# A change to a kernel

A Trainium2 kernel in Tile for eight cores. Each change is traced through the code before it is run; then its result is given, and at the end why.

## The inputs

From the reference program:

~~~python
kernel_name = 'mk_adj_resnorm_d4_adj_r2_a24ce0'
~~~

The reference program's inputs, by name, type and shape, before any split over the cores:

~~~text
x: bfloat16 [2048, 128]
adj: bfloat16 [2048, 2048]
L0_gnn_kernel: bfloat16 [128, 128]
L0_gnn_bias: bfloat16 [128]
L1_gnn_weight: bfloat16 [128, 128]
L2_gnn_W_self: bfloat16 [128, 128]
L2_gnn_W_neigh: bfloat16 [128, 128]
L3_gnn_msg_w: bfloat16 [128, 256]
L3_gnn_msg_b: bfloat16 [128]
L3_gnn_upd_w: bfloat16 [128, 256]
L3_gnn_upd_b: bfloat16 [128]
L3_gnn_ln_w: bfloat16 [128]
L3_gnn_ln_b: bfloat16 [128]
~~~

## The kernel

This version passes the check below. Parts that the changes do not touch are left out, as marked.

~~~python
import random
import concourse.bass as bass
import concourse.tile as tile
from concourse import mybir
BF = mybir.dt.bfloat16
F16 = mybir.dt.float16
F32 = mybir.dt.float32
I32 = mybir.dt.int32
ALU = mybir.AluOpType
ACTF = mybir.ActivationFunctionType
ENG = mybir.EngineType
GROUP = [list(range(8))]
EVEN = float(1 << 24)
CAP = 208
def input_shard_spec():
    return {}
class Sched:
    LAT = {"PE": 0.20, "ACT": 0.16, "DVE": 0.13, "POOL": 0.15, "SP": 0.0, "NET": 0.0, "ALL": 0.1}
    FILL_END = 30.0
    LG = 300
    KIND = "PAADDADAPDDDPDDP"
    SEED, SPREAD = 43125, 5.0
    BIAS = {"ACT": 0.5, "POOL": 1}
    def __init__(self, banks, make_tile):
        self.ops = []
        self.banks = {c: list(ts) for c, ts in banks.items()}
        self.make_tile = make_tile
        self.B = {}
        self.at = {}
    def given(self, name, time):
        self.at[name] = time
    def op(self, eng, fn, r="", w="", prio=0, alloc=None, free="", after=0.0):
        alts = eng if isinstance(eng, list) else [eng]
        self.ops.append(dict(alts=alts, fn=fn, r=r.split(), w=w.split(), prio=prio, alloc=alloc,
                             free=free.split(), after=after, seq=len(self.ops), users=[]))
    def run(self):
        LAT = self.LAT
        ops = self.ops
        at = dict(self.at)
        at = {k: (v, "NET") for k, v in at.items()}
        writer = {}
        for o in ops:
# ... lines 43 to 48 left out
        for o in reversed(ops):
            for n in o["r"]:
                if n in writer:
                    writer[n]["users"].append(o)
        rng = random.Random(self.SEED)
        for o in ops:
            o["eff"] = o["prio"] + self.SPREAD * rng.uniform(-1.0, 1.0) * (o["prio"] >= 200)
        moved = True
        while moved:
            moved = False
            for o in reversed(ops):
                e = min([o["eff"]] + [u["eff"] for u in o["users"]])
# ... lines 61 to 71 left out
        while todo:
            cands = []
            for o in todo:
                rt = o["after"]
                ok = True
                for n in o["r"]:
                    if n not in at:
                        ok = False
                        break
                    e, g = at[n]
# ... lines 82 to 84 left out
                if o["alloc"]:
# ... lines 86 to 88 left out
                    rt = max(rt, min(freeb[c])[0] + 0.2)
                cands.append((rt, o))
            best = None
            for g in ("PE", "ACT", "DVE", "POOL", "SP", "NET", "ALL"):
# ... lines 93 to 141 left out
        def make(o):
            if o["alloc"] and o["seq"] not in made:
                made.add(o["seq"])
                self.B[o["alloc"][1]] = self.make_tile(o["tag"])
        pes = [o for _, _, g, o in order if g == "PE"]
# ... lines 147 to 163 left out
def kernel(tc, ins, outs):
    nc = tc.nc
    out = outs[0]
    V, S, G, T = nc.vector, nc.scalar, nc.gpsimd, nc.tensor
    E_ = {"DVE": V, "POOL": G}
    with tc.sbuf_pool(name="sb", bufs=1) as sb, tc.sbuf_pool(name="fb", bufs=1) as fb, \
            tc.psum_pool(name="ps", bufs=1) as ps, \
            tc.manual_schedule(engines={ENG.PE, ENG.Activation, ENG.DVE, ENG.Pool, ENG.SP}):
        adj_v = ins["adj"].rearrange("(p h r) j -> p h r j", h=2, r=8)
        x_b = ins["x"].rearrange("(p b) d -> p b d", b=16)
        W = {}
        def load(name, shape, src, eng=nc.sync, dt=BF):
            W[name] = sb.tile(shape, dt, name="w_" + name)
            eng.dma_start(out=W[name][:], in_=src)
        def row(k):
            return ins[k].rearrange("(a f) -> a f", a=1)
        for k in ("b0", "ub"):
            W[k] = sb.tile([128, 128], BF, name="w_" + k)
# ... lines 182 to 184 left out
        load("x1", [128, 8, 128], x_b[:, 8:16, :], nc.scalar)
        pid, pid_v, pid_g = nc.sync.partition_id(), nc.vector.partition_id(), nc.gpsimd.partition_id()
        nc.scalar.dma_start(out=W["b0"][0:1, :], in_=row("L0_gnn_bias"))
        for h in range(2):
            load("a%d" % h, [128, 2048], adj_v[:, h, bass.ds(pid, 1), :].rearrange("p a j -> p (a j)"))
# ... lines 190 to 193 left out
        load("uw", [128, 256], ins["L3_gnn_upd_w"][:, :])
        nc.sync.dma_start(out=W["ub"][0:1, :], in_=row("L3_gnn_upd_b"))
        load("mb", [128, 128], row("L3_gnn_msg_b").broadcast_to([128, 128]))
        load("lw", [128, 128], row("L3_gnn_ln_w").broadcast_to([128, 128]))
        load("lb", [128, 128], row("L3_gnn_ln_b").broadcast_to([128, 128]))
        def const(name, val):
            t = sb.tile([128, 128], BF, name=name)
            V.memset(t[:], val)
            return t
        zeros = const("zeros", 0.0)
        onesf = const("onesf", 1.0)
        halves = const("halves", 0.5)
        sixes = const("sixes", 6.0)
        o32 = sb.tile([128, 128], F32, name="o32")
        V.memset(o32[:], 1.0)
        def fill_where(name, src, pattern, base, mult, op, fill, dt=BF):
            t = sb.tile([128, 128], dt, name=name)
            G.affine_select(out=t[:], in_=src, pattern=pattern, compare_op=op, fill=fill, base=base,
                            channel_multiplier=mult)
            return t
        ident = fill_where("ident", onesf[:], [[-1, 128]], 0, 1, ALU.is_equal, 0.0)
        first = fill_where("first", onesf[:], [[0, 128]], 0, 1, ALU.is_equal, 0.0)
        S.preload_act_table(ACTF.Abs_reciprocal_sqrt)
        warm = ps.tile([128, 512], F32, name="warm", tag="y1")
        def filler(n, bank):
            dst = warm if bank is None else bank
            for _ in range(n):
                T.matmul(dst[:, 0:128], zeros[:], zeros[:], start=True, stop=True)
        filler(2, None)
        ident32 = fill_where("ident32", o32[:], [[-1, 128]], 0, 1, ALU.is_equal, 0.0, F32)
        tri1s = fill_where("tri1s", onesf[:], [[1, 128]], 0, -1, ALU.is_gt, 0.0)
        trih = fill_where("trih", halves[:], [[1, 128]], 0, -1, ALU.is_ge, 0.0)
        trihs = fill_where("trihs", halves[:], [[1, 128]], 0, -1, ALU.is_gt, 0.0)
        trin = fill_where("trin", zeros[:], [[-1, 128]], 0, 1, ALU.is_gt, -1.0)
        sub1 = fill_where("sub1", zeros[:], [[1, 128]], -1, -1, ALU.not_equal, -1.0)
        iotaI = sb.tile([128, 384], I32, name="iotaI")
        G.iota(iotaI[:], pattern=[[1, 384]], base=0, channel_multiplier=0)
        cmat = sb.tile([128, 128], BF, name="cmat")
        V.tensor_scalar(cmat[:], ident[:], -1.0 / 128, None, ALU.add)
        tri2 = sb.tile([128, 128], BF, name="tri2")
        V.scalar_tensor_tensor(tri2[:], tri1s[:], 2.0, ident[:], ALU.mult, ALU.add)
        ntri2 = sb.tile([128, 128], BF, name="ntri2")
        V.tensor_scalar(ntri2[:], tri2[:], -1.0, None, ALU.mult)
        diff = sb.tile([128, 128], BF, name="diff")
        V.tensor_tensor(diff[:], sub1[:], ident[:], ALU.add)
        iotaA = sb.tile([128, CAP], F16, name="iotaA")
        V.tensor_copy(iotaA[:], iotaI[:, 0:CAP])
        iotaB = sb.tile([128, CAP], F16, name="iotaB")
        V.tensor_scalar(iotaB[:], iotaI[:, 384 - CAP:384], -1.0, 383.0, ALU.mult, ALU.add)
        iotaA4 = sb.tile([128, CAP], F16, name="iotaA4")
        V.tensor_scalar(iotaA4[:], iotaA[:], 4.0, 2.0, ALU.mult, ALU.add)
        iotaB4 = sb.tile([128, CAP], F16, name="iotaB4")
        V.tensor_scalar(iotaB4[:], iotaB[:], 4.0, 2.0, ALU.mult, ALU.add)
        iota1 = sb.tile([128, 384], F16, name="iota1")
        V.tensor_scalar(iota1[:], iotaI[:], 2.0, 1.0, ALU.mult, ALU.add)
        eps = sb.tile([128, 3], F32, name="eps")
        V.memset(eps[:, 0:1], 1e-5)
        V.memset(eps[:, 1:2], 1e-6)
        V.memset(eps[:, 2:3], 768.0)
        half = sb.tile([128, 1], F32, name="half")
        V.memset(half[:], -0.5)
        aggd = [sb.tile([128, 128], F32, name="aggd%d" % h) for h in range(2)]
        for h in range(2):
            G.memset(aggd[h][:], 0.0)
        tiles = {}
        def tl(name, shape, dt=BF):
            tiles[name] = sb.tile(shape, dt, name=name)
            return tiles[name]
        gz = [[tl("g%d%d" % (l, h), [128, 8, 128]) for h in range(2)] for l in range(4)]
        sc = Sched({"a": ["a%d" % i for i in range(6)], "y0": ["y0"], "y1": ["y1"]},
                   lambda tag: ps.tile([128, 512], F32, name="bk_" + tag, tag=tag))
        B, op = sc.B, sc.op
        sc.filler = filler
        def bbf(name, n):
            return B[name][:].bitcast(BF)[:, 0:n]
        for n, t in (("K", 2.0), ("x0", 3.4), ("x1", 4.3), ("a0", 5.83), ("a1", 7.15), ("b0", 7.0), ("W1", 7.1),
                     ("Wn", 7.3), ("Ws", 7.5), ("mw", 7.7), ("uw", 7.9), ("ub", 8.1), ("mb", 9.0), ("lw", 10.0),
                     ("lb", 10.0)):
            sc.given(n, t)
        def copy(g, dst, src):
            if g == "ACT":
                S.copy(dst, src)
            else:
                E_[g].tensor_copy(dst, src)
        def scaled(g, dst, src, k):
            if g == "ACT":
                S.activation(dst, src, ACTF.Copy, scale=k)
            else:
                V.tensor_scalar(dst, src, k, None, ALU.mult)
        def evac(n, psum_bf=False):
            return [("ACT", 0.05 + n / 1200), ("DVE", 0.064 + n / (1920 if psum_bf else 960))]
        MM, MM256, MM512 = 0.066, 0.11, 0.263
        with tc.collective(replica_groups=GROUP, shared_outs=[t[:] for l in gz for t in l], sems=8) as cc:
# ... lines 287 to 290 left out
                def f(g, q=q):
                    for k in range(4):
                        T.transpose(bbf("xt%d" % q, 512)[:, 128 * k:128 * k + 128],
                                    W["x%d" % (q // 2)][:, 4 * (q % 2) + k, :], ident[:])
# ... lines 295 to 298 left out
                def f(g, q=q):
                    for k in range(4):
                        T.matmul(B["xm%d" % q][:, 128 * k:128 * k + 128], tiles["xT%d" % q][:, 128 * k:128 * k + 128],
                                 W["K"][:], start=True, stop=True)
# ... lines 303 to 308 left out
            def atb(h, b):
                return at[h][b // 4][:, b % 4, :]
# ... lines 311 to 313 left out
                    def f(g, h=h, q=q, nm=nm):
                        for k in range(4):
                            T.transpose(bbf(nm, 512)[:, 128 * k:128 * k + 128], av[h][:, 4 * q + k, :], ident[:])
# ... lines 317 to 320 left out
            def transposed(nm, src):
                def f(g):
                    for k in range(2):
                        T.transpose(bbf("tp" + nm, 256)[:, 128 * k:128 * k + 128], W[src][:, 128 * k:128 * k + 128], ident[:])
                op(("PE", 2 * MM), f, r=src, w="tp" + nm, prio=500, alloc=("a", "tp" + nm))
                tl(nm, [128, 256])
                op(evac(256, True), lambda g: copy(g, tiles[nm][:], bbf("tp" + nm, 256)), r="tp" + nm, w=nm, prio=500,
                   free="tp" + nm)
            def centred(nm, srcs, rd, prio):
                def f(g):
                    for k, s in enumerate(srcs()):
                        T.matmul(B["cw" + nm][:, 128 * k:128 * k + 128], cmat[:], s, start=True, stop=True)
                n = 128 * len(rd.split()) if nm != "mdc" else 256
                op(("PE", 2 * MM), f, r=rd, w="cw" + nm, prio=prio, alloc=("a", "cw" + nm))
                tl(nm, [128, n])
                op(evac(n), lambda g: copy(g, tiles[nm][:], B["cw" + nm][:, 0:n]), r="cw" + nm, w=nm, prio=prio,
                   free="cw" + nm)
# ... lines 338 to 342 left out
            CH = 50
# ... lines 344 to 364 left out
                    op(("DVE", 0.07), lambda g: V.tensor_scalar(ve[:], mv[:, 1:2], 1e-5, None, ALU.add), r="mv" + k, w="ve" + k, prio=prio)
                    op(("POOL", 0.5), lambda g: G.tensor_tensor(r_[:], ve[:], half[:], ALU.pow), r="ve" + k, w="rs" + k, prio=prio)
            def send(l, h, src, rd, prio):
                def f(g):
                    dst = gz[l][h]
                    sem = cc.sems[2 * l + h]
                    cc.remote_dma_broadcast_einops(dst[:], src[:], remote_sem=sem, repeat="R p f -> S p R f")
                    cc.wait_inc(sem, 16, acquire=[dst[:]])
                op(("POOL", 0.05), f, r=rd, w="send%d%d" % (l, h), prio=prio)
                op(("NET", 2.1), None, r="send%d%d" % (l, h), w="g%d%d" % (l, h), prio=prio)
            def turn(l, h, wname, n, prio):
                k = "%d%d" % (l, h)
                t = tiles["t" + k]
                tl("tT" + k, [128, 128])
                op(("PE", 0.131), lambda g: T.transpose(B["c" + k][:, 0:128], t[:], ident32[:]), r="t" + k, w="tt" + k,
                   prio=prio, alloc=("y%d" % h, "c" + k))
                op(("ACT", 0.16), lambda g: S.copy(tiles["tT" + k][:], B["c" + k][:, 0:128]), r="tt" + k, w="tT" + k,
                   prio=prio)
                op(("PE", 0.066 if n == 128 else 0.107),
                   lambda g: T.matmul(B["c" + k][:, 128:128 + n], tiles["tT" + k][:], tiles[wname][:], start=True, stop=True),
                   r="tT%s %s" % (k, wname), w="c" + k, prio=prio)
            def resid(l, h, prio, w=None):
                k = "%d%d" % (l, h)
                op([("POOL", 0.763), ("DVE", 0.256)], lambda g: E_[g].tensor_scalar(
                    tiles["x" + k][:], tiles["t" + k][:], tiles["mv" + k][:, 0:1], tiles["rs" + k][:, 0:1],
                    ALU.subtract, ALU.mult), r="rs%s" % k, w="xn" + k, prio=prio)
# ... lines 391 to 394 left out
                    def f(g, h=h, q=q):
                        for k in range(4):
                            T.matmul(B["y0%d" % h][:, 0:129], at[h][q][:, k, :], xw[q][:, k, :],
                                     start=(q == 0 and k == 0), stop=(q == 3 and k == 3), skip_group_check=True)
                            if q == 0 and k == 0:
                                T.matmul(B["y0%d" % h][:, 0:128], first[:], W["b0"][:], start=False, stop=False,
                                         skip_group_check=True)
# ... lines 402 to 404 left out
                op(("DVE", 0.2), lambda g, h=h: V.scalar_tensor_tensor(
                    tiles["t0%d" % h][:], B["y0%d" % h][:, 0:128], 0.0,
                    W["x%d" % h][:, bass.ds(pid_v, 1), :].rearrange("p a d -> p (a d)"), ALU.max, ALU.add),
                    r=y, w="t0%d" % h, prio=P0, free="y0%d" % h)
# ... lines 409 to 411 left out
                op(("DVE", 0.07), lambda g, h=h: V.tensor_scalar(sm[h][:, 1:2], B["y0%d" % h][:, 128:129], 1.0, None, ALU.max),
                   r=y, w="dg%d" % h, prio=P0 + 0.5, free="y0%d" % h)
# ... lines 414 to 418 left out
                op(("DVE", 0.32), lambda g, h=h, k=k: V.tensor_scalar(tiles["sn" + k][:], B["c" + k][:, 128:256],
                                                                    tiles["rs" + k][:], sm[h][:, 0:1], ALU.mult, ALU.mult),
                   r="c%s rs%s dinv%d" % (k, k, h), w="sn" + k, prio=P0, free="c" + k)
                send(0, h, tiles["sn" + k], "sn" + k, P0)
                resid(0, h, 520)
            def agg_layer(l, h, prio, own):
# ... lines 425 to 427 left out
                if own:
                    op(("PE", MM), lambda g: T.matmul(B[yb][:, 0:128], ident[:], tiles["sn%d%d" % (l - 1, h)][:],
                                                      start=True, stop=False),
                       r="sn%d%d" % (l - 1, h), w=yb + "s", prio=prio, alloc=("y%d" % h, yb))
                    prev = yb + "s"
                for hs in range(2):
                    def f(g, hs=hs):
                        for r in range(8):
                            T.matmul(B[yb][:, 0:128], atb(h, 8 * hs + r), gz[l - 1][hs][:, r, :],
                                     start=(not own and hs == 0 and r == 0), stop=(hs == 1 and r == 7))
# ... lines 438 to 443 left out
            for h in range(2):
                k, P1 = "1%d" % h, CH + 2 + h
                y = agg_layer(1, h, P1, True)
                op(("DVE", 0.26), lambda g, h=h, k=k: V.scalar_tensor_tensor(
                    tiles["t" + k][:], B["y" + k][:, 0:128], sm[h][:, 0:1], tiles["x0%d" % h][:], ALU.mult, ALU.add),
                    r="%s xn0%d" % (y, h), w="t" + k, prio=P1, free="y" + k)
                stats(k, tiles["t" + k], "t" + k, P1)
# ... lines 451 to 455 left out
                op(("DVE", 0.26), lambda g, h=h, k=k: V.scalar_tensor_tensor(
                    tiles["xs%d" % h][:], B["c" + k][:, 256:384], tiles["rs" + k][:], tiles["x" + k][:], ALU.mult, ALU.add),
                    r="c%s xn%s sn%s" % (k, k, k), w="xs%d" % h, prio=P1 + 5, free="c" + k)
            for h in range(2):
                k, P2 = "2%d" % h, CH + 4 + h
                y = agg_layer(2, h, P2, False)
                op(("DVE", 0.26), lambda g, h=h, k=k: V.scalar_tensor_tensor(
                    tiles["t" + k][:], B["y" + k][:, 0:128], sm[h][:, 2:3], tiles["xs%d" % h][:], ALU.mult, ALU.add),
                    r="%s xs%d rdeg%d" % (y, h, h), w="t" + k, prio=P2, free="y" + k)
                stats(k, tiles["t" + k], "t" + k, P2)
# ... lines 466 to 474 left out
                op(("DVE", 0.26), lambda g, h=h, k=k: V.scalar_tensor_tensor(
                    tiles["so%d" % h][:], B["c" + k][:, 256:384], tiles["rs" + k][:], W["mb"][:], ALU.mult, ALU.add),
                    r="c%s rs%s mb sn%s" % (k, k, k), w="so%d" % h, prio=P2 + 0.5, free="c" + k)
                resid(2, h, 560)
                op([("POOL", 0.4), ("DVE", 0.13)], lambda g, h=h, k=k: E_[g].tensor_tensor(tiles["pd%d" % h][:], tiles["so%d" % h][:], tiles["sn" + k][:], ALU.add),
                   r="so%d sn%s" % (h, k), w="pd%d" % h, prio=P2 + 6)
                op(("PE", 0.131), lambda g, h=h, k=k: T.transpose(B["x3t%d" % h][:, 0:128], tiles["x" + k][:], ident32[:]),
                   r="xn" + k, w="x3t%d" % h, prio=570, alloc=("a", "x3t%d" % h))
                op(evac(128), lambda g, h=h: copy(g, tiles["x3T%d" % h][:], B["x3t%d" % h][:, 0:128]), r="x3t%d" % h, w="x3T%d" % h,
                   prio=570, free="x3t%d" % h)
                op(("POOL", 0.45), lambda g, h=h, k=k: G.tensor_tensor(tiles["x3l%d" % h][:], tiles["x" + k][:], W["lb"][:], ALU.add),
                   r="xn%s lb" % k, w="x3l%d" % h, prio=580)
            mask, cnt, lists, incl, tot, pos, sdiag = [], [], [], [], [], [], []
            for h in range(2):
                mask.append(tl("mask%d" % h, [128, 2048]))
                cnt.append(tl("cnt%d" % h, [128, 16]))
                lists.append(tl("lists%d" % h, [128, 96], F32))
                incl.append(lists[h][:, 0:16])
                tot.append(lists[h][:, 32:48])
                pos.append([tl("pos%d%d" % (h, q), [128, 4, 128], F16) for q in range(4)])
                sdiag.append(tl("sdiag%d" % h, [128, 128]))
            mvw = [mask[h][:].rearrange("p (j b) -> p b j", b=16) for h in range(2)]
            for h in range(2):
                PM = 200 + 20 * h
                op(("DVE", 0.6), lambda g, h=h: V.tensor_scalar(mask[h][:], W["a%d" % h][:], 0.0, None, ALU.not_equal),
                   r="a%d" % h, w="mk%d" % h, prio=20 + h)
                def f(g, h=h):
                    own = mvw[h][:, bass.ds(pid_g + 8 * h, 1), :].rearrange("p b j -> p (b j)")
                    G.affine_select(out=own, in_=own, pattern=[[-1, 128]], compare_op=ALU.not_equal, fill=0.0, base=0,
                                    channel_multiplier=1)
                op(("POOL", 0.24), f, r="mk%d" % h, w="mask%d" % h, prio=20 + h)
                op(("POOL", 0.24), lambda g, h=h: G.affine_select(
                    out=sdiag[h][:], in_=av[h][:, bass.ds(pid_g + 8 * h, 1), :].rearrange("p b j -> p (b j)"),
                    pattern=[[-1, 128]], compare_op=ALU.is_equal, fill=0.0, base=0, channel_multiplier=1),
                    r="a%d" % h, w="sdiag%d" % h, prio=590)
                s2 = lists[h][:, 16:32]
                rk = tl("rk%d" % h, [128, 16], F32)
                for n, q in enumerate((0, 2, 1, 3)):
                    nm = "pp%d%d" % (h, q)
                    def f(g, h=h, q=q, nm=nm):
                        for k in range(4):
                            T.matmul(B[nm][:, 128 * k:128 * k + 128], mvw[h][:, 4 * q + k, :], tri2[:], start=True, stop=True)
                    op(("PE", 4 * MM), f, r="mask%d" % h + (" incl0" if h else ""), w=nm, prio=PM, alloc=("a", nm))
                    def e(g, q=q, nm=nm, rk=rk):
                        last = B[nm][:].rearrange("p (k i) -> p k i", k=4)[:, :, 127]
                        if g == "ACT":
                            S.activation(rk[:, 4 * q:4 * q + 4], last, ACTF.Copy, bias=0.5)
                        else:
                            V.tensor_scalar(rk[:, 4 * q:4 * q + 4], last, 0.5, None, ALU.add)
                    op([("ACT", 0.07), ("DVE", 0.07)], e,
                        r=nm, w="rk%d%d" % (h, q), prio=PM)
                    def e(g, h=h, q=q, nm=nm, s2=s2):
                        pp = B[nm][:].rearrange("p (k i) -> p k i", k=4)
                        if g == "ACT":
                            for k in range(4):
                                S.activation(pos[h][q][:, k, :], pp[:, k, :], ACTF.Identity, bias=s2[:, 4 * q + k:4 * q + k + 1])
                        else:
                            V.tensor_tensor(pos[h][q][:], pp, s2[:, 4 * q:4 * q + 4].unsqueeze(2).broadcast_to([128, 4, 128]), ALU.add)
                    op([("ACT", 1.0), ("DVE", 0.6)], e, r=nm + " incl%d" % h, w="pos%d%d" % (h, q), prio=PM + 1 + 2 * n, free=nm)
                op(("DVE", 0.08), lambda g, h=h, rk=rk: V.tensor_scalar(cnt[h][:], rk[:], EVEN, -EVEN, ALU.add, ALU.add),
                   r=" ".join("rk%d%d" % (h, q) for q in range(4)), w="cnt%d" % h, prio=PM)
                def f(g, h=h):
                    cp = B["cp%d" % h]
                    T.matmul(cp[:, 0:16], trih[:], cnt[h][:], start=True, stop=True)
                    T.matmul(cp[:, 16:24], tri1s[:], cnt[h][:, 0:8], start=True, stop=True)
                    T.matmul(cp[:, 24:32], trin[:], cnt[h][:, 8:16], start=True, stop=False)
                    T.matmul(cp[:, 24:32], onesf[:], sixes[:, 0:8], start=False, stop=True)
                    T.matmul(cp[:, 32:48], halves[:], cnt[h][:], start=True, stop=True)
                    T.matmul(cp[:, 48:64], trihs[:], cnt[h][:], start=True, stop=True)
                    T.matmul(cp[:, 64:80], ntri2[:], cnt[h][:], start=True, stop=True)
                    T.matmul(cp[:, 80:96], ident[:], cnt[h][:], start=True, stop=True)
                op(("PE", 0.1), f, r="cnt%d" % h, w="ips%d" % h, prio=PM, alloc=("a", "cp%d" % h))
                op([("ACT", 0.13), ("DVE", 0.165)], lambda g, h=h: copy(g, lists[h][:], B["cp%d" % h][:, 0:96]),
                   r="ips%d" % h, w="incl%d" % h, prio=PM, free="cp%d" % h)
            def by_tile(P, g, dst, fn):
                fn(dst(0), P[:, 0:128], g, True, True)
                fn(dst(1), P[:, 128:256], g, True, False)
                fn(dst(1), P[:, 256:384], g + 8, False, True)
                fn(dst(2), P[:, 384:512], g + 8, True, True)
            def t3(name):
                return B[name][:, 0:384].rearrange("p (t e) -> p t e", t=3)
            for n in range(16):
                h, gr = n // 8, n % 8
                PN = 240 + 10 * n if n < 8 else 700 + 10 * n
                PN = 205 + 8 * gr + 100 * h if n else 205
                PN = 210 + 5 * n
                vb, P = tl("vb%d" % n, [128, 2, CAP]), tl("P%d" % n, [128, 2 * (512 - CAP)])
                G.memset(P[:, CAP:512 - CAP], 0.0)
                R, ag, SE = tl("R%d" % n, [128, 3, 128]), tl("ag%d" % n, [128, 3, 128]), tl("S%d" % n, [128, 3, 128])
                kind = Sched.KIND[n]
                if kind == "A":
                    for w, io in ((0, iotaA4), (1, iotaB4)):
                        i = 8 * w + gr
                        op(("ACT", 0.31), lambda g, w=w, io=io, i=i, h=h, vb=vb: S.activation(
                            vb[:, w], io[:], ACTF.Abs, bias=lists[h][:, 64 + i:65 + i]), r="incl%d" % h, w="vb%d_%d" % (n, w), prio=PN)
                        op([("DVE", 0.184), ("POOL", 0.75)], lambda g, w=w, i=i, h=h, vb=vb, P=P: E_[g].tensor_scalar(
                            P[:, (512 - CAP) * w:(512 - CAP) * w + CAP], vb[:, w], lists[h][:, 80 + i:81 + i], None, ALU.is_lt),
                            r="vb%d_%d" % (n, w), w="P%d_%d" % (n, w), prio=PN + 1)
                else:
                    for w, io in ((0, iotaA), (1, iotaB)):
                        op([("DVE", 0.184), ("POOL", 0.75)], lambda g, w=w, io=io, h=h, gr=gr, vb=vb: E_[g].tensor_scalar(
                            vb[:, w], io[:], incl[h][:, 8 * w + gr:8 * w + gr + 1], None, ALU.is_lt),
                            r="incl%d" % h, w="vb%d_%d" % (n, w), prio=PN)
                if kind == "D":
                    for w, io in ((0, iotaA), (1, iotaB)):
                        op(("DVE", 0.34), lambda g, w=w, io=io, h=h, gr=gr, vb=vb, P=P: V.scalar_tensor_tensor(
                            P[:, (512 - CAP) * w:(512 - CAP) * w + CAP], io[:], lists[h][:, 48 + 8 * w + gr:49 + 8 * w + gr],
                            vb[:, w], ALU.is_ge, ALU.mult), r="vb%d_%d" % (n, w), w="P%d_%d" % (n, w), prio=PN + 1)
                elif kind == "P":
                    op(("PE", 0.213), lambda g, n=n, vb=vb: T.matmul(B["pps%d" % n][:, 0:2 * CAP], diff[:], vb[:].rearrange("p w e -> p (w e)"),
                                                                   start=True, stop=True),
                       r="vb%d_0 vb%d_1" % (n, n), w="pps%d" % n, prio=PN, alloc=("a", "pps%d" % n))
                    op(evac(2 * CAP), lambda g, n=n, P=P: copy(g, P[:].rearrange("p (w e) -> p w e", w=2)[:, :, 0:CAP], B["pps%d" % n][:, 0:2 * CAP].rearrange("p (w e) -> p w e", w=2)), r="pps%d" % n, w="P%d_0 P%d_1" % (n, n), prio=PN + 1,
                       free="pps%d" % n)
                def f(g, n=n, P=P, gr=gr, h=h):
                    for w in range(2):
                        T.matmul(B["m%d" % n][:, (384 - CAP) * w:(384 - CAP) * w + CAP], pos[h][gr // 4 + 2 * w][:, gr % 4, :],
                                 P[:, (512 - CAP) * w:(512 - CAP) * w + CAP],
                                 start=(w == 0), stop=True, skip_group_check=True)
                op(("PE", 0.213), f,
                    r="P%d_0 P%d_1 pos%d%d pos%d%d" % (n, n, h, gr // 4, h, 2 + gr // 4), w="m%d" % n, prio=PN + 2, alloc=("a", "m%d" % n))
                op(("DVE", 0.469), lambda g, n=n, R=R: V.tensor_tensor(
                    R[:], t3("m%d" % n), iota1[:].rearrange("p (t e) -> p t e", t=3), ALU.is_equal), r="m%d" % n, w="R%d" % n,
                    prio=PN + 2, free="m%d" % n)
                op(("PE", 4 * MM), lambda g, n=n, P=P, gr=gr, h=h: by_tile(
                    P, gr, lambda t: t3("as%d" % n)[:, t, :],
                    lambda d, p, blk, a, z: T.matmul(d, p, atb(h, blk), start=a, stop=z)),
                    r="P%d_0 P%d_1 at%d%d at%d%d" % (n, n, h, gr // 4, h, 2 + gr // 4), w="as%d" % n, prio=PN + 3, alloc=("a", "as%d" % n))
                op(evac(384), lambda g, n=n, ag=ag: copy(g, ag[:], t3("as%d" % n)), r="as%d" % n, w="ag%d" % n, prio=PN + 3,
                   free="as%d" % n)
                def f(g, n=n, R=R):
                    for t in range(3):
                        T.transpose(bbf("rt%d" % n, 384)[:, 128 * t:128 * t + 128], R[:, t, :], ident[:])
                op(("PE", 3 * MM), f, r="R%d" % n, w="rt%d" % n, prio=PN + 3, alloc=("a", "rt%d" % n))
                op(("DVE", 0.269), lambda g, n=n, SE=SE, ag=ag: V.tensor_tensor(
                    SE[:], bbf("rt%d" % n, 384).rearrange("p (t e) -> p t e", t=3), ag[:], ALU.mult),
                    r="rt%d ag%d" % (n, n), w="S%d" % n, prio=PN + 3, free="rt%d" % n)
            ovf = tl("ovf", [128, 3, 2, 8], F32)
            ovm = tl("ovm", [128, 1], F32)
            ovi = tl("ovi", [128, 1], I32)
            keep = tl("keep", [128, 1], F32)
            def f(g):
                for h in range(2):
                    V.tensor_tensor(ovf[:, 0, h], tot[h][:, 0:8], tot[h][:, 8:16], ALU.add)
                    V.tensor_scalar(ovf[:, 1, h], tot[h][:, 0:8], -float(CAP), None, ALU.add)
                    V.tensor_scalar(ovf[:, 2, h], tot[h][:, 8:16], -float(CAP), None, ALU.add)
                V.tensor_scalar(ovf[:, 0], ovf[:, 0], -384.0, None, ALU.add)
                V.reduce_max(ovm[:], ovf[:].rearrange("p a b c -> p (a b c)"), axis=mybir.AxisListType.X)
                V.tensor_scalar(ovi[:], ovm[:], 0.0, None, ALU.max)
                V.tensor_scalar(keep[:], ovm[:], 0.0, None, ALU.is_le)
            op(("DVE", 0.9), f, r="incl0 incl1", w="ovi", prio=585)
            def switch(g):
                S.preload_act_table(ACTF.Gelu)
            op(("ACT", 1.29), switch, r="rs20 rs21 sn20 sn21 so0 so1", w="gelu", prio=CH + 6)
            def dense(g):
                flag = nc.values_load(ovi[0:1, 0:1], min_val=0, max_val=4096)
                with tc.If(flag > 0):
                    dT = fb.tile([128, 128, 16], BF, name="dT")
                    for b in range(16):
                        pt2 = ps.tile([128, 128], BF, name="pt2", tag="y1")
                        T.transpose(pt2[:], gz[2][b // 8][:, b % 8, :], ident[:])
                        V.tensor_copy(dT[:, :, b], pt2[:])
                    for h in range(2):
                        sps = ps.tile([128, 128], BF, name="sps", tag="y1")
                        T.transpose(sps[:], tiles["so%d" % h][:], ident[:])
                        sT = fb.tile([128, 128], F32, name="sT%d" % h)
                        V.tensor_copy(sT[:], sps[:])
                        with tc.For_i(0, 128, 1) as i:
                            rowt = fb.tile([128, 2048], BF, name="row%d" % h)
                            nc.sync.dma_start(out=rowt[:], in_=adj_v[bass.ds(i, 1), h, bass.ds(pid, 1), :].rearrange(
                                "a c j -> (a c) j").broadcast_to([128, 2048]))
                            gd = fb.tile([128, 2048], BF, name="gd%d" % h)
                            S.activation(gd[:], dT[:].rearrange("p a b -> p (a b)"), ACTF.Gelu, bias=sT[:, bass.ds(i, 1)])
                            gg = fb.tile([128, 2048], BF, name="gg%d" % h)
                            V.tensor_tensor_reduce(gg[:], gd[:], rowt[:], 1.0, 0.0, ALU.mult, ALU.add,
                                                   accum_out=aggd[h][:, bass.ds(i, 1)])
            op(("ALL", 0.15), dense, r="g20 g21 so0 so1 ovi gelu", w="dense", prio=CH + 7, alloc=("y1", "dn"), free="dn")
            LG = Sched.LG
            for h in range(2):
                op(("ACT", 0.16), lambda g, h=h: S.activation(tiles["gld%d" % h][:], tiles["pd%d" % h][:], ACTF.Gelu),
                   r="pd%d gelu" % h, w="gld%d" % h, prio=LG)
                op(("PE", MM), lambda g, h=h: T.matmul(B["agg%d" % h][:, 0:128], tiles["gld%d" % h][:], sdiag[h][:], start=True, stop=False),
                   r="gld%d sdiag%d" % (h, h) + (" dense" if h else ""), w="agg%d" % h, prio=LG, alloc=("y%d" % h, "agg%d" % h))
            for n in range(16):
                h, gr = n // 8, n % 8
                P, R, SE, pn = tiles["P%d" % n], tiles["R%d" % n], tiles["S%d" % n], "pre%d" % n
                gl = tl("gl%d" % n, [128, 3, 128])
                wait = (" gl%d" % (n - 4) if n >= 4 else "") + (" S%d" % min(15, n + 3) if n < 13 else "")
                def f(g, R=R, h=h, pn=pn):
                    for t in range(3):
                        T.matmul(t3(pn)[:, t, :], R[:, t, :], tiles["so%d" % h][:], start=(t == 0), stop=False, skip_group_check=True)
                op(("PE", 3 * MM), f, r="R%d so%d" % (n, h) + wait, w=pn + "s", prio=LG + n, alloc=("a", pn))
                def f(g, P=P, gr=gr, pn=pn):
                    T.matmul(t3(pn)[:, 0, :], P[:, 0:128], gz[2][0][:, gr, :], start=False, stop=True, skip_group_check=True)
                    T.matmul(t3(pn)[:, 1, :], P[:, 128:256], gz[2][0][:, gr, :], start=False, stop=False, skip_group_check=True)
                op(("PE", 2 * MM), f, r="g20 " + pn + "s", w=pn + "a", prio=LG + n)
                def f(g, P=P, gr=gr, pn=pn):
                    T.matmul(t3(pn)[:, 1, :], P[:, 256:384], gz[2][1][:, gr, :], start=False, stop=True, skip_group_check=True)
                    T.matmul(t3(pn)[:, 2, :], P[:, 384:512], gz[2][1][:, gr, :], start=False, stop=True, skip_group_check=True)
                op(("PE", 2 * MM), f, r="g21 " + pn + "a", w=pn, prio=LG + n)
                op(("ACT", 0.371), lambda g, gl=gl, pn=pn: S.activation(gl[:], t3(pn), ACTF.Gelu), r=pn + " gelu", w="gl%d" % n, prio=LG + n,
                   free=pn)
                def f(g, gl=gl, SE=SE, h=h, gr=gr):
                    for t in range(3):
                        T.matmul(B["agg%d" % h][:, 0:128], gl[:, t, :], SE[:, t, :], start=False, stop=(gr == 7 and t == 2))
                op(("PE", 3 * MM), f, r="gl%d S%d agg%d" % (n, n, h) + (" ag_%d" % (n - 1) if gr else ""), w="ag_%d" % n, prio=LG + n + 0.5)
            for h in range(2):
                k, PF = str(h), LG + 8 * h + 7.6
                aggb, gn, t_3, u, t_4, tcn, fin = (tl("%s%d" % (nm, h), [128, 128], dt) for nm, dt in (
                    ("aggb", BF), ("gn", F32), ("t3", F32), ("u", F32), ("t4", F32), ("tcn", F32), ("fin", BF)))
                xk = "x2%d" % h
                def f(g, h=h):
                    T.matmul(B["o%d" % h][:, 0:128], first[:], W["ub"][:], start=True, stop=False)
                    T.matmul(B["o%d" % h][:, 0:128], tiles["x3T%d" % h][:], tiles["uwT"][:, 0:128], start=False, stop=False)
                op(("PE", 2 * MM), f, r="x3T%d uwT ub gl%d" % (h, 8 * h + 6), w="op%d" % h, prio=LG + 8 * h + 7, alloc=("a", "o%d" % h))
                op(("DVE", 0.26), lambda g, h=h, aggb=aggb: V.scalar_tensor_tensor(aggb[:], B["agg%d" % h][:, 0:128], keep[:], aggd[h][:],
                                                                                ALU.mult, ALU.add),
                   r="ag_%d dense" % (8 * h + 7), w="aggb%d" % h, prio=PF, free="agg%d" % h)
                op(("PE", MM), lambda g, h=h, aggb=aggb: T.matmul(B["o%d" % h][:, 0:128], aggb[:], tiles["uwT"][:, 128:256], start=False, stop=True),
                   r="aggb%d op%d" % (h, h), w="o%d" % h, prio=PF)
                def f(g, h=h, gn=gn):
                    S.activation(gn[:], B["o%d" % h][:, 0:128], ACTF.Gelu)
                    if h == 1:
                        S.preload_act_table(ACTF.Abs_reciprocal_sqrt)
                op(("ACT", 0.16), f, r="o%d" % h, w="gn%d" % h, prio=PF, free="o%d" % h)
                op(("DVE", 0.2), lambda g, gn=gn, t_3=t_3, xk=xk: V.tensor_tensor(t_3[:], gn[:], tiles[xk][:], ALU.add),
                   r="gn%d xn2%d" % (h, h), w="t3%d" % h, prio=PF)
                rsq = "ACT" if h else "POOL"
                stats("3" + k, t_3, "t3" + k, PF, rsq)
                op(("DVE", 0.26), lambda g, u=u, t_3=t_3, k=k: V.scalar_tensor_tensor(u[:], t_3[:], tiles["mv3" + k][:, 0:1], W["lw"][:],
                                                                                   ALU.subtract, ALU.mult),
                   r="mv3%s lw" % k, w="u" + k, prio=PF + 0.5)
                op(("DVE", 0.26), lambda g, u=u, t_4=t_4, k=k: V.scalar_tensor_tensor(t_4[:], u[:], tiles["rs3" + k][:], tiles["x3l" + k][:],
                                                                                   ALU.mult, ALU.add),
                   r="u%s rs3%s x3l%s" % (k, k, k), w="t4" + k, prio=PF)
                stats("4" + k, t_4, "t4" + k, PF, rsq)
                op(("DVE", 0.2), lambda g, tcn=tcn, t_4=t_4, k=k: V.tensor_scalar(tcn[:], t_4[:], tiles["mv4" + k][:, 0:1], None, ALU.subtract),
                   r="mv4" + k, w="tcn" + k, prio=PF + 0.5)
                op(("DVE", 0.2), lambda g, tcn=tcn, fin=fin, k=k: V.tensor_scalar(fin[:], tcn[:], tiles["rs4" + k][:], None, ALU.mult),
                   r="tcn%s rs4%s" % (k, k), w="fin" + k, prio=PF)
                send(3, h, fin, "fin" + k, PF)
                op(("SP", 0.1), lambda g, h=h: nc.sync.dma_start(out=out.rearrange("(p b) d -> p b d", b=16)[:, 8 * h:8 * h + 8, :],
                                                                 in_=gz[3][h][:]),
                   r="g3%d" % h, w="out%d" % h, prio=PF)
            sc.run()
~~~

## The check

Each version is built for the chip and then run in the instruction-level simulator with its race detector on. The run must end, and the outputs must be finite and agree with the reference within bounds. A version can fail by a data race, a semaphore race, a deadlock, NaN or inf, wrong values, a read of memory that it has not written, or a refusal by the build. The simulator fills memory that was never written with NaN and refuses most reads of bytes that still belong to an earlier tile. Tile gives a tile its slot at its first write; tiles of one tag take their slots in the order in which the code first writes them, while other ready work may be reordered; a deadlock over slots is found when the kernel is built.

## Change 1, to the kernel above

~~~diff
--- before.py
+++ after.py
@@ -18,9 +18,9 @@
     LAT = {"PE": 0.20, "ACT": 0.16, "DVE": 0.13, "POOL": 0.15, "SP": 0.0, "NET": 0.0, "ALL": 0.1}
     FILL_END = 30.0
     LG = 300
-    KIND = "PAADDADAPDDDPDDP"
-    SEED, SPREAD = 43125, 5.0
-    BIAS = {"ACT": 0.5, "POOL": 1}
+    KIND = "SSSSSSSSSSSSSSSS"
+    SEED, SPREAD = 826256, 5.0
+    BIAS = {"ACT": 0.3, "POOL": 1}
     def __init__(self, banks, make_tile):
         self.ops = []
         self.banks = {c: list(ts) for c, ts in banks.items()}
@@ -204,6 +204,10 @@
         onesf = const("onesf", 1.0)
         halves = const("halves", 0.5)
         sixes = const("sixes", 6.0)
+        room1 = sb.tile([128, 16], BF, name="room1")
+        V.memset(room1[:], -CAP / 128)
+        room2 = sb.tile([128, 8], BF, name="room2")
+        V.memset(room2[:], -3.0)
         o32 = sb.tile([128, 128], F32, name="o32")
         V.memset(o32[:], 1.0)
         def fill_where(name, src, pattern, base, mult, op, fill, dt=BF):
@@ -484,13 +488,12 @@
                    prio=570, free="x3t%d" % h)
                 op(("POOL", 0.45), lambda g, h=h, k=k: G.tensor_tensor(tiles["x3l%d" % h][:], tiles["x" + k][:], W["lb"][:], ALU.add),
                    r="xn%s lb" % k, w="x3l%d" % h, prio=580)
-            mask, cnt, lists, incl, tot, pos, sdiag = [], [], [], [], [], [], []
+            lists = tl("lists", [128, 2, 104], F32)
+            mask, cnt, incl, pos, sdiag = [], [], [], [], []
             for h in range(2):
                 mask.append(tl("mask%d" % h, [128, 2048]))
                 cnt.append(tl("cnt%d" % h, [128, 16]))
-                lists.append(tl("lists%d" % h, [128, 96], F32))
-                incl.append(lists[h][:, 0:16])
-                tot.append(lists[h][:, 32:48])
+                incl.append(lists[:, h, 0:16])
                 pos.append([tl("pos%d%d" % (h, q), [128, 4, 128], F16) for q in range(4)])
                 sdiag.append(tl("sdiag%d" % h, [128, 128]))
             mvw = [mask[h][:].rearrange("p (j b) -> p b j", b=16) for h in range(2)]
@@ -507,7 +510,7 @@
                     out=sdiag[h][:], in_=av[h][:, bass.ds(pid_g + 8 * h, 1), :].rearrange("p b j -> p (b j)"),
                     pattern=[[-1, 128]], compare_op=ALU.is_equal, fill=0.0, base=0, channel_multiplier=1),
                     r="a%d" % h, w="sdiag%d" % h, prio=590)
-                s2 = lists[h][:, 16:32]
+                s2 = lists[:, h, 16:32]
                 rk = tl("rk%d" % h, [128, 16], F32)
                 for n, q in enumerate((0, 2, 1, 3)):
                     nm = "pp%d%d" % (h, q)
@@ -539,12 +542,16 @@
                     T.matmul(cp[:, 16:24], tri1s[:], cnt[h][:, 0:8], start=True, stop=True)
                     T.matmul(cp[:, 24:32], trin[:], cnt[h][:, 8:16], start=True, stop=False)
                     T.matmul(cp[:, 24:32], onesf[:], sixes[:, 0:8], start=False, stop=True)
-                    T.matmul(cp[:, 32:48], halves[:], cnt[h][:], start=True, stop=True)
-                    T.matmul(cp[:, 48:64], trihs[:], cnt[h][:], start=True, stop=True)
-                    T.matmul(cp[:, 64:80], ntri2[:], cnt[h][:], start=True, stop=True)
-                    T.matmul(cp[:, 80:96], ident[:], cnt[h][:], start=True, stop=True)
+                    T.matmul(cp[:, 32:48], trihs[:], cnt[h][:], start=True, stop=True)
+                    T.matmul(cp[:, 48:64], ntri2[:], cnt[h][:], start=True, stop=True)
+                    T.matmul(cp[:, 64:80], ident[:], cnt[h][:], start=True, stop=True)
+                    T.matmul(cp[:, 80:96], halves[:], cnt[h][:], start=True, stop=False)
+                    T.matmul(cp[:, 80:96], onesf[:], room1[:], start=False, stop=True)
+                    T.matmul(cp[:, 96:104], halves[:], cnt[h][:, 0:8], start=True, stop=False)
+                    T.matmul(cp[:, 96:104], halves[:], cnt[h][:, 8:16], start=False, stop=False)
+                    T.matmul(cp[:, 96:104], onesf[:], room2[:], start=False, stop=True)
                 op(("PE", 0.1), f, r="cnt%d" % h, w="ips%d" % h, prio=PM, alloc=("a", "cp%d" % h))
-                op([("ACT", 0.13), ("DVE", 0.165)], lambda g, h=h: copy(g, lists[h][:], B["cp%d" % h][:, 0:96]),
+                op([("ACT", 0.14), ("DVE", 0.175)], lambda g, h=h: copy(g, lists[:, h], B["cp%d" % h][:, 0:104]),
                    r="ips%d" % h, w="incl%d" % h, prio=PM, free="cp%d" % h)
             def by_tile(P, g, dst, fn):
                 fn(dst(0), P[:, 0:128], g, True, True)
@@ -553,6 +560,8 @@
                 fn(dst(2), P[:, 384:512], g + 8, True, True)
             def t3(name):
                 return B[name][:, 0:384].rearrange("p (t e) -> p t e", t=3)
+            below = tl("below", [128, 16, 2, CAP])
+            G.memset(below[0:1], 0.0)
             for n in range(16):
                 h, gr = n // 8, n % 8
                 PN = 240 + 10 * n if n < 8 else 700 + 10 * n
@@ -566,19 +575,26 @@
                     for w, io in ((0, iotaA4), (1, iotaB4)):
                         i = 8 * w + gr
                         op(("ACT", 0.31), lambda g, w=w, io=io, i=i, h=h, vb=vb: S.activation(
-                            vb[:, w], io[:], ACTF.Abs, bias=lists[h][:, 64 + i:65 + i]), r="incl%d" % h, w="vb%d_%d" % (n, w), prio=PN)
+                            vb[:, w], io[:], ACTF.Abs, bias=lists[:, h, 48 + i:49 + i]), r="incl%d" % h, w="vb%d_%d" % (n, w), prio=PN)
                         op([("DVE", 0.184), ("POOL", 0.75)], lambda g, w=w, i=i, h=h, vb=vb, P=P: E_[g].tensor_scalar(
-                            P[:, (512 - CAP) * w:(512 - CAP) * w + CAP], vb[:, w], lists[h][:, 80 + i:81 + i], None, ALU.is_lt),
+                            P[:, (512 - CAP) * w:(512 - CAP) * w + CAP], vb[:, w], lists[:, h, 64 + i:65 + i], None, ALU.is_lt),
                             r="vb%d_%d" % (n, w), w="P%d_%d" % (n, w), prio=PN + 1)
                 else:
                     for w, io in ((0, iotaA), (1, iotaB)):
                         op([("DVE", 0.184), ("POOL", 0.75)], lambda g, w=w, io=io, h=h, gr=gr, vb=vb: E_[g].tensor_scalar(
                             vb[:, w], io[:], incl[h][:, 8 * w + gr:8 * w + gr + 1], None, ALU.is_lt),
                             r="incl%d" % h, w="vb%d_%d" % (n, w), prio=PN)
+                if kind == "S":
+                    op([("SP", 0.4)], lambda g, n=n, vb=vb: nc.sync.dma_start(out=below[1:128, n], in_=vb[0:127]),
+                       r="vb%d_0 vb%d_1" % (n, n), w="vd%d" % n, prio=PN)
+                    op(("NET", 1.9), None, r="vd%d" % n, w="vs%d" % n, prio=PN)
+                    op([("DVE", 0.3), ("POOL", 1.2)], lambda g, n=n, vb=vb, P=P: E_[g].tensor_tensor(
+                        P[:].rearrange("p (w e) -> p w e", w=2)[:, :, 0:CAP], vb[:], below[:, n], ALU.subtract),
+                        r="vs%d" % n, w="P%d_0 P%d_1" % (n, n), prio=PN + 1)
                 if kind == "D":
                     for w, io in ((0, iotaA), (1, iotaB)):
                         op(("DVE", 0.34), lambda g, w=w, io=io, h=h, gr=gr, vb=vb, P=P: V.scalar_tensor_tensor(
-                            P[:, (512 - CAP) * w:(512 - CAP) * w + CAP], io[:], lists[h][:, 48 + 8 * w + gr:49 + 8 * w + gr],
+                            P[:, (512 - CAP) * w:(512 - CAP) * w + CAP], io[:], lists[:, h, 32 + 8 * w + gr:33 + 8 * w + gr],
                             vb[:, w], ALU.is_ge, ALU.mult), r="vb%d_%d" % (n, w), w="P%d_%d" % (n, w), prio=PN + 1)
                 elif kind == "P":
                     op(("PE", 0.213), lambda g, n=n, vb=vb: T.matmul(B["pps%d" % n][:, 0:2 * CAP], diff[:], vb[:].rearrange("p w e -> p (w e)"),
@@ -609,20 +625,14 @@
                 op(("DVE", 0.269), lambda g, n=n, SE=SE, ag=ag: V.tensor_tensor(
                     SE[:], bbf("rt%d" % n, 384).rearrange("p (t e) -> p t e", t=3), ag[:], ALU.mult),
                     r="rt%d ag%d" % (n, n), w="S%d" % n, prio=PN + 3, free="rt%d" % n)
-            ovf = tl("ovf", [128, 3, 2, 8], F32)
             ovm = tl("ovm", [128, 1], F32)
             ovi = tl("ovi", [128, 1], I32)
             keep = tl("keep", [128, 1], F32)
             def f(g):
-                for h in range(2):
-                    V.tensor_tensor(ovf[:, 0, h], tot[h][:, 0:8], tot[h][:, 8:16], ALU.add)
-                    V.tensor_scalar(ovf[:, 1, h], tot[h][:, 0:8], -float(CAP), None, ALU.add)
-                    V.tensor_scalar(ovf[:, 2, h], tot[h][:, 8:16], -float(CAP), None, ALU.add)
-                V.tensor_scalar(ovf[:, 0], ovf[:, 0], -384.0, None, ALU.add)
-                V.reduce_max(ovm[:], ovf[:].rearrange("p a b c -> p (a b c)"), axis=mybir.AxisListType.X)
+                V.reduce_max(ovm[:], lists[:, :, 80:104], axis=mybir.AxisListType.XY)
                 V.tensor_scalar(ovi[:], ovm[:], 0.0, None, ALU.max)
                 V.tensor_scalar(keep[:], ovm[:], 0.0, None, ALU.is_le)
-            op(("DVE", 0.9), f, r="incl0 incl1", w="ovi", prio=585)
+            op(("DVE", 0.35), f, r="incl0 incl1", w="ovi", prio=585)
             def switch(g):
                 S.preload_act_table(ACTF.Gelu)
             op(("ACT", 1.29), switch, r="rs20 rs21 sn20 sn21 so0 so1", w="gelu", prio=CH + 6)
@@ -640,12 +650,12 @@
                         sT = fb.tile([128, 128], F32, name="sT%d" % h)
                         V.tensor_copy(sT[:], sps[:])
                         with tc.For_i(0, 128, 1) as i:
-                            rowt = fb.tile([128, 2048], BF, name="row%d" % h)
+                            rowt = fb.tile([128, 2048], BF, name="row")
                             nc.sync.dma_start(out=rowt[:], in_=adj_v[bass.ds(i, 1), h, bass.ds(pid, 1), :].rearrange(
                                 "a c j -> (a c) j").broadcast_to([128, 2048]))
-                            gd = fb.tile([128, 2048], BF, name="gd%d" % h)
+                            gd = fb.tile([128, 2048], BF, name="gd")
                             S.activation(gd[:], dT[:].rearrange("p a b -> p (a b)"), ACTF.Gelu, bias=sT[:, bass.ds(i, 1)])
-                            gg = fb.tile([128, 2048], BF, name="gg%d" % h)
+                            gg = fb.tile([128, 2048], BF, name="gg")
                             V.tensor_tensor_reduce(gg[:], gd[:], rowt[:], 1.0, 0.0, ALU.mult, ALU.add,
                                                    accum_out=aggd[h][:, bass.ds(i, 1)])
             op(("ALL", 0.15), dense, r="g20 g21 so0 so1 ovi gelu", w="dense", prio=CH + 7, alloc=("y1", "dn"), free="dn")
@@ -658,7 +668,7 @@
             for n in range(16):
                 h, gr = n // 8, n % 8
                 P, R, SE, pn = tiles["P%d" % n], tiles["R%d" % n], tiles["S%d" % n], "pre%d" % n
-                gl = tl("gl%d" % n, [128, 3, 128])
+                gl = tiles["vb%d" % n][:].rearrange("p w e -> p (w e)")[:, 0:384].rearrange("p (t e) -> p t e", t=3)
                 wait = (" gl%d" % (n - 4) if n >= 4 else "") + (" S%d" % min(15, n + 3) if n < 13 else "")
                 def f(g, R=R, h=h, pn=pn):
                     for t in range(3):
@@ -672,7 +682,7 @@
                     T.matmul(t3(pn)[:, 1, :], P[:, 256:384], gz[2][1][:, gr, :], start=False, stop=True, skip_group_check=True)
                     T.matmul(t3(pn)[:, 2, :], P[:, 384:512], gz[2][1][:, gr, :], start=False, stop=True, skip_group_check=True)
                 op(("PE", 2 * MM), f, r="g21 " + pn + "a", w=pn, prio=LG + n)
-                op(("ACT", 0.371), lambda g, gl=gl, pn=pn: S.activation(gl[:], t3(pn), ACTF.Gelu), r=pn + " gelu", w="gl%d" % n, prio=LG + n,
+                op(("ACT", 0.371), lambda g, gl=gl, pn=pn: S.activation(gl, t3(pn), ACTF.Gelu), r=pn + " gelu", w="gl%d" % n, prio=LG + n,
                    free=pn)
                 def f(g, gl=gl, SE=SE, h=h, gr=gr):
                     for t in range(3):
~~~

### Trace

1. The hunks in diff order:
   - `KIND` becomes sixteen "S"; `SEED` and `BIAS` change.
   - New `room1` [128,16] and `room2` [128,8], bf16.
   - `lists0/1` [128,96] become one `lists` [128,2,104]; `tot` goes; `incl` and `s2` become slices of it.
   - The `cp` matmuls move columns and grow to 104; the copy reads 0:104.
   - New `below` [128,16,2,208], with row 0 memset by Pool.
   - The A and D readers get new column indices.
   - The S branch: an SP DMA, a NET step, a subtract into `P`.
   - `ovf` and its seven small operations go; `reduce_max` uses XY.
   - In `dense`, `row`, `gd` and `gg` lose their `%d`.
   - `gl` becomes a view of `vb%d`.

2. Does the schedule change alone break something? `KIND[n]` is read at n = 0, 7, 15 as "S", and the string has sixteen letters. With "S" the `else` branch runs, so `vb` gets `iota < incl` for w = 0 and 1. The "P" branch does not run, so no `pps` bank is allocated and there are fewer claims on the six "a" banks. The body of `run` is partly left out, so the order picked by the new seed cannot be formed. The names in `r` and `w` still decide which operation may go before which.

3. Are the `room` constants exact? -208/128 = -1.625 is exact in bf16. The ones matmul over 128 partitions gives -208. -3 × 128 = -384. The old code subtracted `CAP` from each total and 384 from the pair sum, so these are the same values. Both tiles are written by `V.memset` in the prologue before the matmuls read them.

4. Is any `cp` column unwritten or cleared? The groups write 0:16, 16:24, 24:32, 32:48, 48:64, 64:80, 80:96, 96:104. All 104 are covered. The bank is one 2 KiB bank and 104 × 4 = 416 bytes fit. A `start=True` clears bits over the whole bank, not data, as the Trainium skill's page on PSUM says. Groups 80:96 (two matmuls) and 96:104 (three) each finish before another start, so no partial sum is lost. `cnt[h][:, 0:8]` and `[:, 8:16]` both go through `halves`, giving tot[gr] + tot[gr+8] - 384, as before.

5. Do all readers follow the move? Trihs was 48, now 32: D reads `32 + 8 * w + gr`, at most 47. Ntri2 was 64, now 48: the A bias reads `48 + i`. Ident was 80, now 64: the A comparison reads `64 + i`. `incl` is 0:16 and `s2` is 16:32, both unmoved. No printed line still uses `lists[h]` or `tot`.

6. Is the flag right? `lists[:, :, 80:104]` is [128,2,24], and XY reduces both free dimensions into `ovm` [128,1]. The 48 values are the same 48 that `ovf` held. Both halves are written before this, through `r="incl0 incl1"`. The dtype is F32. `ovi` and `keep` follow as before, on DVE, with the dependencies ordered by the framework.

7. Who writes `below` before it is read? Row 0 of all sixteen n comes from `G.memset(below[0:1], 0.0)`, which is emitted before `sc.run()`. Rows 1 to 127 of slice n come from `below[1:128, n] <- vb[0:127]`. For n = 0 that is 127 rows of 416 elements, 832 bytes each; n = 7 and n = 15 are the same with their own slice. The subtract reads 128 rows of slice n, all of them written. Slices of different n are disjoint, as are row 0 and rows 1:128.

8. Is the subtract ordered after the data lands? The DMA reads both `vb` halves (`r="vb%d_0 vb%d_1"`). The subtract reads `vs`, which reads `vd`, so it is emitted after the DMA. `below` is a tracked tile, so the framework waits on the DMA's completion. The NET estimate of 1.9 is only a time, not the guard. SP is an HWDGE queue and it is a plain bf16 copy, which the Trainium skill's DMA page permits there. 127 descriptors are far below 65,535.

9. Is the arithmetic the same as `diff`? `sub1` holds -1 where column = partition + 1, and `diff` adds the identity. So the product at row j is vb[j] - vb[j-1], and row 0 is vb[0]. The subtract gives vb[p] - below[p] = vb[p] - vb[p-1], and vb[0] - 0. Values are 0 or 1, so bf16 is exact.

10. Are the shapes and gaps right? `P` has 608 columns, viewed as 2 × 304 and sliced to 208: columns 0:208 and 304:512. The memset fills 208:304. `by_tile` reads 0:512, all written. Operands are three SBUF tensors starting at partition 0, legal on DVE and Pool.

11. Can `gl` overwrite a `vb` still in use? `vb` has 416 elements and the view takes 384, as three of 128. `vb` is read by the DMA and by the subtract. `gl` needs `pre`, which needs `P`, which needs the subtract, which needs the completed DMA. So all readers end first, and tracking on the same tile adds the wait. The three matmuls read `gl[:, t, :]` for t = 0, 1, 2. No later `vb` write follows.

12. Do the shared names in `dense` cycle? `row` of h = 1 waits for the last use of `row` of h = 0. That use, the `tensor_tensor_reduce`, lies in the earlier loop, which finishes before the second one starts and does not need the second. `gd` and `gg` likewise. `sT0` and `sT1` stay separate, so each loop's bias survives.

13. Space: `below` adds 16 × 2 × 208 × 2 = 13,312 bytes. The dropped `gl` tiles give back 16 × 768 = 12,288, and the three merged names 3 × 4,096 = 12,288. The total falls.

14. Could SP block the rest? Its new DMAs wait for `vb`, which needs `incl`, which needs masks and counts computed earlier. Nothing there waits for a later SP output, so there is no cycle in the printed names. A single `lists` tile may add waits between h = 0 readers and the h = 1 copy, but these point backwards in the emitted order.

15. No fault survives. The riskiest new access is the read of `below[:, n]` across the DMA. It is closed by `r="vs%d"` after `vd`, with the tracked tile and the row 0 memset. What remains open is the unseen part of `run` under the new seed. The forecast is a pass.

Verdict before the run: it passes the check (chance of passing: 80 in 100).

### Result

The version passed the check.

## Why change 1 passed

A near version read memory that it had not written, or went out of bounds:

~~~text
concourse.bass_interp.WorkerFailure: Worker process crashed during simulation: 1 (exit code 1), 2 (exit code 1), 3 (exit code 1), 4 (exit code 1), 5 (exit code 1), 6 (exit code 1), 7 (exit code 1), 8 (exit code 1)
Worker 1 raised RuntimeError: Attempt to read data for psum tensor bk_a0_691 (id: 33) accessed memory that's potentially conflicting with
- bk_a0_678 (line 268, id: 31)
(The other workers' errors are in this exception's `raised`, and on stderr.)
~~~

From that version to this one (the hunks that bear on the fault; 4 others are left out):

~~~diff
--- before.py
+++ after.py
@@ -543,14 +543,14 @@
                     T.matmul(cp[:, 24:32], trin[:], cnt[h][:, 8:16], start=True, stop=False)
                     T.matmul(cp[:, 24:32], onesf[:], sixes[:, 0:8], start=False, stop=True)
-                    T.matmul(cp[:, 48:64], trihs[:], cnt[h][:], start=True, stop=True)
-                    T.matmul(cp[:, 64:80], ntri2[:], cnt[h][:], start=True, stop=True)
-                    T.matmul(cp[:, 80:96], ident[:], cnt[h][:], start=True, stop=True)
-                    T.matmul(cp[:, 96:112], halves[:], cnt[h][:], start=True, stop=False)
-                    T.matmul(cp[:, 96:112], onesf[:], room1[:], start=False, stop=True)
-                    T.matmul(cp[:, 112:120], halves[:], cnt[h][:, 0:8], start=True, stop=False)
-                    T.matmul(cp[:, 112:120], halves[:], cnt[h][:, 8:16], start=False, stop=False)
-                    T.matmul(cp[:, 112:120], onesf[:], room2[:], start=False, stop=True)
+                    T.matmul(cp[:, 32:48], trihs[:], cnt[h][:], start=True, stop=True)
+                    T.matmul(cp[:, 48:64], ntri2[:], cnt[h][:], start=True, stop=True)
+                    T.matmul(cp[:, 64:80], ident[:], cnt[h][:], start=True, stop=True)
+                    T.matmul(cp[:, 80:96], halves[:], cnt[h][:], start=True, stop=False)
+                    T.matmul(cp[:, 80:96], onesf[:], room1[:], start=False, stop=True)
+                    T.matmul(cp[:, 96:104], halves[:], cnt[h][:, 0:8], start=True, stop=False)
+                    T.matmul(cp[:, 96:104], halves[:], cnt[h][:, 8:16], start=False, stop=False)
+                    T.matmul(cp[:, 96:104], onesf[:], room2[:], start=False, stop=True)
                 op(("PE", 0.1), f, r="cnt%d" % h, w="ips%d" % h, prio=PM, alloc=("a", "cp%d" % h))
-                op([("ACT", 0.15), ("DVE", 0.19)], lambda g, h=h: copy(g, lists[:, h], B["cp%d" % h][:, 0:120]),
+                op([("ACT", 0.14), ("DVE", 0.175)], lambda g, h=h: copy(g, lists[:, h], B["cp%d" % h][:, 0:104]),
                    r="ips%d" % h, w="incl%d" % h, prio=PM, free="cp%d" % h)
             def by_tile(P, g, dst, fn):
~~~

The easiest break was the copy out of the counting bank, `copy(g, lists[:, h], B["cp%d" % h][:, 0:104])`, because every column it reads must have been written by that tile's own matmuls. Here the groups fill 0:16, 16:24, 24:32, 32:48, 48:64, 64:80, 80:96 and 96:104 with no gap.

The near version went from 24:32 straight to `cp[:, 48:64]`, with its last group at 112:120, and copied `0:120`. Columns 32:48, sixteen fp32 words per partition, were never written under `cp`, so they still belonged to the bank's previous tile. The message fits: a read of `bk_a0_691` that conflicts with `bk_a0_678` in the same tag `a0`. It does not name the reading instruction; in the printed hunks the copy of `0:120` is the read that takes in columns its own tile never wrote, and the repair closes that gap.

The deciding rule, refusal of bytes that still belong to an earlier tile, comes from the stated check and the message. In the kernel before the change, `T.matmul(cp[:, 32:48], halves[:], cnt[h][:], start=True, stop=True)` covered those columns. The near version's readers of `lists` are among the hunks left out, so whether the stale words would matter on a chip is open (not run).

The trace in hindsight. The forecast was right. Step 4 decided it: it listed the eight column groups, found "All 104 are covered", and matched them with the copy of 0:104. The near version fails at exactly that point, and step 5's moved indices (D up to 47, A from 48 and 64) match the packed layout.

The recounted figures hold: 416 bytes of bank, 48 flag values, 832 bytes per shifted row, 13,312 bytes for `below` against 12,288 given back twice.

The run settles for the simulator the doubts about the new order (steps 2 and 14) and the tracking across the DMA (step 8). Steps 2 and 14 rested partly on the left-out body of `run`, and step 15 named the `below` read as riskiest rather than the `cp` copy.

To carry over. When the columns of a shared PSUM result are renumbered, list the ranges that its matmuls write and compare them with the full range that the evacuating copy reads: a gap that nobody uses later is still read by the copy.
